# Shorter start-up of the first batch: the first row turns, their high and low parts, and the order of weight loads and first projections

A Trainium2 kernel in raw Bass, reviewed for correctness before it was run.

## The reference

~~~python
import numpy as np
import jax
import jax.numpy as jnp
def _softmax(x, axis=-1):
    return jax.nn.softmax(x, axis=axis)
def _gelu(x):
    return jax.nn.gelu(x, approximate=True)
def _silu(x):
    return jax.nn.silu(x)
def _sigmoid(x):
    return jax.nn.sigmoid(x)
def _layernorm(x, axis=-1, eps=1e-05):
    m = jnp.mean(x, axis=axis, keepdims=True)
    v = jnp.var(x, axis=axis, keepdims=True)
    return (x - m) / jnp.sqrt(v + eps)
def _scatter_add(tgt, idx, src, axis=0):
    return tgt.at[idx].add(src)
def _segment_sum(src, seg, n):
    return jax.ops.segment_sum(src, seg, n)
kernel_name = 'mk_adaln_d1_jaxref_r4_e501ff'
def setup_inputs(seed: int=0):
    np.random.seed(seed)
    _w = jnp.asarray
    def _L0_attn_setup():
        import jax, jax.numpy as jnp
        import numpy as np
        N_HEAD = 16
        key = jax.random.key(seed)
        k1, k2, k3 = jax.random.split(key, 3)
        B, T, C = (4, 512, 512)
        x = jax.random.normal(k1, (B, T, C), dtype=jnp.float32)
        W_attn = jax.random.normal(k2, (3 * C, C), dtype=jnp.float32) * 0.02
        W_proj = jax.random.normal(k3, (C, C), dtype=jnp.float32) * 0.02
        return {'x': x, 'W_attn': W_attn, 'W_proj': W_proj}
    _L0_attn_in = _L0_attn_setup()
    def _L0_ffn_setup():
        import jax, jax.numpy as jnp
        import numpy as np
        B, P = (32, 64)
        DIMS = [512, 1024, 1024, 512]
        key = jax.random.key(seed)
        ks = jax.random.split(key, 7)
        def lin(k, fan_out, fan_in):
            s = 1.0 / np.sqrt(fan_in)
            return jax.random.uniform(k, (fan_out, fan_in), jnp.float32, -s, s)
        return {'classifier_input': jax.random.normal(ks[0], (B, P, DIMS[0]), jnp.float32), 'W1': lin(ks[1], DIMS[1], DIMS[0]), 'b1': jax.random.uniform(ks[2], (DIMS[1],), jnp.float32, -0.02, 0.02), 'W2': lin(ks[3], DIMS[2], DIMS[1]), 'b2': jax.random.uniform(ks[4], (DIMS[2],), jnp.float32, -0.02, 0.02), 'W3': lin(ks[5], DIMS[3], DIMS[2]), 'b3': jax.random.uniform(ks[6], (DIMS[3],), jnp.float32, -0.02, 0.02)}
    _L0_ffn_in = _L0_ffn_setup()
    _L0_c = _w((lambda *s: np.random.randn(*s).astype(np.float32) * 0.05)(8, 512))
    _L0_wmod = _w((lambda *s: np.random.randn(*s).astype(np.float32) * 0.05)(512, 6 * 512) * 512 ** (-0.5))
    _d = {'L0_attn_x': _L0_attn_in['x'], 'L0_attn_W_attn': _L0_attn_in['W_attn'], 'L0_attn_W_proj': _L0_attn_in['W_proj'], 'L0_ffn_W1': _L0_ffn_in['W1'], 'L0_ffn_b1': _L0_ffn_in['b1'], 'L0_ffn_W2': _L0_ffn_in['W2'], 'L0_ffn_b2': _L0_ffn_in['b2'], 'L0_ffn_W3': _L0_ffn_in['W3'], 'L0_ffn_b3': _L0_ffn_in['b3'], 'L0_c': _L0_c, 'L0_wmod': _L0_wmod}
    _x0 = _d['L0_attn_x']
    _d['L0_attn_x'] = jax.random.normal(jax.random.fold_in(jax.random.key(seed), 1), (8, 512, 512), dtype=_x0.dtype)
    del _x0
    return _d
def reference(L0_attn_x, L0_attn_W_attn, L0_attn_W_proj, L0_ffn_W1, L0_ffn_b1, L0_ffn_W2, L0_ffn_b2, L0_ffn_W3, L0_ffn_b3, L0_c, L0_wmod):
    def _L0_attn_ref(x, W_attn, W_proj):
        import jax, jax.numpy as jnp
        import numpy as np
        N_HEAD = 16
        B, T, C = x.shape
        H = N_HEAD
        d = C // H
        qkv = jnp.einsum('btc,fc->btf', x, W_attn)
        q, k, v = jnp.split(qkv, 3, axis=-1)
        q = q.reshape(B, T, H, d).transpose(0, 2, 1, 3)
        k = k.reshape(B, T, H, d).transpose(0, 2, 1, 3)
        v = v.reshape(B, T, H, d).transpose(0, 2, 1, 3)
        att = jnp.einsum('bhqd,bhkd->bhqk', q, k)
        causal = jnp.tril(jnp.ones((T, T), dtype=bool))
        att = jnp.where(causal, att, -jnp.inf)
        att = jax.nn.softmax(att / jnp.sqrt(jnp.asarray(d, att.dtype)), axis=-1)
        out = jnp.einsum('bhqk,bhkd->bhqd', att, v)
        out = out.transpose(0, 2, 1, 3).reshape(B, T, C)
        return jnp.einsum('btc,oc->bto', out, W_proj)
    def _L0_ffn_ref(classifier_input, W1, b1, W2, b2, W3, b3):
        import jax, jax.numpy as jnp
        import numpy as np
        B, P = (32, 64)
        DIMS = [512, 1024, 1024, 512]
        x = classifier_input
        x = jax.nn.relu(jnp.einsum('bpd,hd->bph', x, W1) + b1)
        x = jax.nn.relu(jnp.einsum('bpd,hd->bph', x, W2) + b2)
        out = jnp.einsum('bpd,od->bpo', x, W3) + b3
        return out
    x = L0_attn_x
    mod = (_silu(L0_c) @ L0_wmod).reshape(L0_c.shape[0], 6, 1, -1)
    sa, ca, ga, sb, cb, gb = (mod[:, 0], mod[:, 1], mod[:, 2], mod[:, 3], mod[:, 4], mod[:, 5])
    ga = (2 * (ga >= 0) - 1) * jnp.maximum(jnp.abs(ga), 0.25)
    gb = (2 * (gb >= 0) - 1) * jnp.maximum(jnp.abs(gb), 0.25)
    h = _layernorm(x, axis=-1) * (1 + ca) + sa
    x = x + ga * _L0_attn_ref(h, L0_attn_W_attn, L0_attn_W_proj)
    h = _layernorm(x, axis=-1) * (1 + cb) + sb
    x = x + gb * _L0_ffn_ref(h, L0_ffn_W1, L0_ffn_b1, L0_ffn_W2, L0_ffn_b2, L0_ffn_W3, L0_ffn_b3)
    return x
_drawn_inputs = setup_inputs
def setup_inputs(seed=0):
    import zlib
    import numpy as np
    out = dict(_drawn_inputs(seed))
    spreads = {}
    factors = {'L0_attn_W_attn': 8.0,
     'L0_attn_W_proj': 8.0,
     'L0_ffn_W1': 10.56,
     'L0_ffn_b1': 64.0,
     'L0_ffn_b2': 64.0,
     'L0_ffn_b3': 63.723,
     'L0_ffn_W2': 2.973}
    for name, (base, spread) in spreads.items():
        noise = np.random.default_rng([zlib.crc32(name.encode()), seed]).standard_normal(out[name].shape)
        drawn = base * np.exp(spread * noise) if base else spread * noise
        out[name] = jnp.asarray(drawn.astype(out[name].dtype))
    for name, factor in factors.items():
        out[name] = (out[name] * factor).astype(out[name].dtype)
    return out
~~~

## The kernel before

This version passed the check below.

Parts that the change does not touch are left out, as marked.

~~~python
from contextlib import ExitStack
import concourse.bass as bass
from concourse import mybir
F32 = mybir.dt.float32
F32R = mybir.dt.float32r
F16 = mybir.dt.float16
BF16 = mybir.dt.bfloat16
ALU = mybir.AluOpType
ACT = mybir.ActivationFunctionType
AX = mybir.AxisListType
P = 128
B, T, C = 8, 512, 512
H, D = 16, 32
F = 1024
NC_ = C // P
NF = F // P
NT = T // P
PAIRS = H // 2
GROUPS = H // 4
UNITS = 5
SOFTMAX_SCALE = float(D) ** -0.5
P_SHIFT = 12 * 0.6931471805599453
MASKED = -1e30
EPS = 1e-5
GATE_FLOOR = 0.25
VW = 3 * D + 1
TERMS = ((0, 0), (0, 1), (1, 0))
# ... lines 28 to 32 left out
class Memory:
    def __init__(self, nc, ctx):
        self.nc, self.ctx = nc, ctx
    def sb(self, name, shape, dt=F32):
        return self.ctx.enter_context(self.nc.sbuf_tensor(name, shape, dt))
    def banks(self, name, n):
        return [self.ctx.enter_context(self.nc.psum_tensor(f"{name}{i}", [P, 512], F32)) for i in range(n)]
    def sem(self, name):
        return self.ctx.enter_context(self.nc.semaphore(name))
# ... lines 42 to 49 left out
SHIFT, SCALE, GATE = range(3)
MOD_LOADS = [(3 * s + j, j) for s in range(2) for j in (SHIFT, SCALE)] + [(3 * s + GATE, s) for s in range(2)]
W_BLOCK = 2 * P
W_ORDER = [0, C, 2 * C, W_BLOCK, C + W_BLOCK, 2 * C + W_BLOCK]
BY_QUERY = ((0, 0, 3, 0), (1, 0, 2, 0), (1, 0, 0, 384), (2, 1, 3, 0), (3, 1, 2, 0), (3, 1, 0, 384),
            (4, 0, 1, 0), (4, 1, 1, 256))
BY_KEY = ((0, 0, 0, 0), (1, 0, 3, 0), (1, 0, 1, 128), (2, 1, 0, 0), (3, 1, 3, 0), (3, 1, 1, 128),
          (4, 0, 2, 0), (4, 1, 2, 256))
LO_ON_POOL = (0, 1, 3, 4)
LO_ON_DVE = (2,)
# ... lines 60 to 71 left out
TURN, QK, V = "turn", "qk", "v"
def qk(f):
    return [(QK, f, c) for c in range(NC_)]
def values(g, t):
    return [(V, g, t, i) for i in range(2)]
NEXT_FROM = 4
SEQUENCE = [(TURN, c) for c in range(NC_)] + qk(0) + qk(1) + qk(2) + qk(3) + values(0, 0) + values(0, 1) \
    + values(0, 2) + qk(4) + values(0, 3) + qk(5) + qk(6) + qk(7) \
    + values(1, 0) + values(1, 1) + values(1, 2) + values(1, 3)
SECOND_STATS_AT = [(1, 0, 3), (1, 1, 0), (1, 1, 1), (1, 1, 3)]
SECOND_NORM_AT = [(1, 2, 3), (1, 3, 0), (1, 3, 1), (1, 3, 3)]
STATS_AT = [(2, 7, 1), (2, 7, 3), (1, 0, 1), (1, 0, 3)]
NORM_AT = [(1, 1, 1), (1, 1, 3), (1, 3, 1), (1, 3, 3)]
PER_SLOT = (4, 6, 6, 6, 6, 6, 7, 7)
TURN_AT = (2, 3, 3, 4)
CARRIED_AT = (0, 0, 1, 1)
SLOT_ORDER = [(NEXT_FROM + i) % PAIRS for i in range(PAIRS)]
WORK = {p: [[] for _ in range(UNITS)] for p in SLOT_ORDER}
# ... lines 90 to 92 left out
CARRIED = [[item for item, at in zip(SEQUENCE[sum(PER_SLOT):], CARRIED_AT) if at == u] for u in range(UNITS)]
assert sum(PER_SLOT) + len(CARRIED_AT) == len(SEQUENCE)
def last_item(item):
    return item[0] == TURN or item[-1] == (NC_ - 1 if item[0] == QK else 1)
def row_step(at, second, b, p, u):
    for ahead in (1, 2):
# ... lines 99 to 102 left out
def unit_of(item):
    return item if item[0] == TURN else item[:-1]
ORDER = [unit_of(i) for i in SEQUENCE if last_item(i)]
LIN = len(ORDER)
assert LIN % 2 == 0
def layer_program(nc, mem, x, wqkv_t, c_t, wmod, ident, mod_cols, attn_dram, gate_dram, y_dram, y2_dram, x2_dram,
# ... lines 109 to 150 left out
        prob_hi = amem.sb("prob_hi", [P, 2, UNITS, 512], F16)
        prob_lo = amem.sb("prob_lo", [P, 2, UNITS, 512], F16)
        o_sum = amem.sb("o_sum", [P, 2, NT, 2, D])
        o_rcp = amem.sb("o_rcp", [P, 2, NT, 2, 1])
        o = amem.sb("o_rows", [P, 2, NT, P])
        score_bank, key_bank, lin_bank = amem.banks("score", 2), amem.banks("key_score", 2), amem.banks("lin", 2)
        o_bank, turn_bank = amem.banks("o_bank", 1)[0], amem.banks("turn", 1)[0]
    c_in, gates_out = mem.sem("c_in"), mem.sem("gates_out")
    raw_in = [mem.sem(f"raw_in{k}") for k in range(len(W_ORDER))]
    wm_in = [mem.sem(f"wm_in{j}") for j in range(2)]
    pool_step, exp_done, silu_step, mod_mm, mod_row, mod_turned, mod_taken, gate_row, gate_step, w_hi, w_lo = (
        mem.sem(n) for n in ("pool_step", "exp_done", "silu_step", "mod_mm", "mod_row", "mod_turned", "mod_taken",
                             "gate_row", "gate_step", "w_hi", "w_lo"))
    wm_gate_in = mem.sem("wm_gate_in")
    x_in = [mem.sem(f"x_in{t}") for t in range(NT)]
    aggr_done, var_ready, rstd_ready, x_norm, mod_ready = (
        mem.sem(n) for n in ("aggr_done", "var_ready", "rstd_ready", "x_norm", "mod_ready"))
    lin_done, lin_act, lin_taken, h_low = (mem.sem(n) for n in ("lin_done", "lin_act", "lin_taken", "h_low"))
    v_mid_ready, v_split = (mem.sem(n) for n in ("v_mid_ready", "v_split"))
    stack_in = [mem.sem(f"stack_in{g}") for g in range(GROUPS)]
    first_stack_in = [mem.sem(f"first_stack_in{j}") for j in range(4)]
    score_done, score_taken, max_hi, turn_done, turn_taken = (
        mem.sem(n) for n in ("score_done", "score_taken", "max_hi", "turn_done", "turn_taken"))
    max_in = [mem.sem(f"max_in{p}") for p in range(PAIRS)]
    key_done, prob_ready, lo_dve, lo_pool, pv_done, o_taken, o_scaled, consts, ones_ready = (
        mem.sem(n) for n in ("key_done", "prob_ready", "lo_dve", "lo_pool", "pv_done", "o_taken", "o_scaled",
                             "consts", "ones_ready"))
    o_out = [mem.sem(f"o_out{g}") for g in range(2)]
    LIN_CREDITS, SCORE_CREDITS, KEY_CREDITS, PV_CREDITS, SCALED_CREDITS, V_CREDITS = 2, 2, 2, 4, 2, 2
    O_CREDITS = 1
    STACK_DMAS = 3 * 4
    MOD_STEPS, GATE_STEPS = 2, 8
    WARM_UP = 16
    V_UNITS = 2 * NT
    def lin_no(n, unit):
        return LIN * n + ORDER.index(unit)
    def w_block(tile, k):
# ... lines 188 to 196 left out
    def load_mod(engine, i):
        column, half = MOD_LOADS[i]
        dst, arrived = (wm[:, half], wm_in[half]) if i < 4 else (wm_gate[:], wm_gate_in)
        engine.dma_start(dst, wmod.rearrange("(c p) n -> p c n", p=P)[:, :, column * C:(column + 1) * C])\
            .then_inc(arrived, 16)
    def lin_bank_of(unit):
        return lin_bank[ORDER.index(unit) % 2]
    def turn_bank_of(n, c):
        return score_bank[c - 2] if n == 0 and c >= 2 else lin_bank_of((TURN, c))
    def full_of(n, c):
        return o[:, c - 2].rearrange("p t n -> p (t n)") if n == 0 and c >= 2 else full[:, c % 2, :]
    def v_no(n, g, t):
# ... lines 209 to 232 left out
    TAIL = 4
# ... lines 234 to 241 left out
    class Released:
        def query_key_weights(self, engine):
            engine.wait_ge(lin_done, lin_no(B - 1, (QK, 2 * GROUPS - 1)) + 1)
        def unit_reached(self, engine, p, u):
            if p < PAIRS:
# ... lines 247 to 249 left out
        def projections(self, engine):
            engine.wait_ge(lin_done, LIN * B)
        def projections_taken(self, engine):
            engine.wait_ge(lin_taken, LIN_CREDITS + LIN * B)
        def query_key_parts(self, engine):
            for g in range(GROUPS):
                engine.wait_ge(stack_in[g], 16 * STACK_DMAS * B)
        def value_rest(self, engine):
            engine.wait_ge(v_split, V_CREDITS + V_UNITS * B)
        def key_scores(self, engine, pair):
            engine.wait_ge(key_done, unit_no(B - 1, pair, UNITS))
        def low_probabilities(self, engine):
            engine.wait_ge(lo_dve, len(LO_ON_DVE) * (PAIRS * B + 1))
# ... lines 263 to 282 left out
    with nc.Block() as block:
        @block.sync
        def _(sp):
# ... lines 286 to 288 left out
            def load_stack(n, g):
                sp.wait_ge(lin_taken, LIN_CREDITS + lin_no(n, (QK, 2 * g + 1)) + 1)
                if n == 0 and g == 0:
                    sp.sem_inc(stack_in[0], 16 * STACK_DMAS)
                    for j in range(4):
                        for block_row in range(3):
                            load_rows(g, block_row, j, first_stack_in[j])
                    return
                if n == 0 and g == 3:
                    sp.wait_ge(gates_out, 16)
                for block_row in range(3):
                    for j in range(4):
                        load_rows(g, block_row, j, stack_in[g])
            def load_rows(g, block_row, j, arrived):
                q_part, k_part = ((0, 0), (1, 0), (0, 1))[block_row]
                src = f32(qk_parts[32 * j:32 * j + 32, g % 2, :, :, :]).rearrange("p s l n -> p (s l) n")
                step = 2 + k_part - q_part
                sp.dma_start(f32(stack[g][32 * block_row:32 * block_row + 32, :, j, :]),
                             src[:, q_part:q_part + step + 1:step, :]).then_inc(arrived, 16)
            def after_item(n, item):
                if item[0] == QK and item[1] % 2 and last_item(item):
                    load_stack(n, item[1] // 2)
            for g in range(2):
                sp.sem_inc(o_out[g], 16)
            load_x(0)
            for k, first in enumerate(W_ORDER):
                sp.dma_start(w_block(raw, k), wqkv_t.rearrange("(c p) n -> p c n", p=P)[:, :, first:first + W_BLOCK])\
                    .then_inc(raw_in[k], 16)
            for half in range(2):
                sp.wait_ge(mod_mm, half + 1)
                load_mod(sp, 2 + half)
            load_mod(sp, 4)
            for item in before_first():
                after_item(0, item)
            def slot(b, p, first, more):
                if first and p == 0:
                    wait_apart(sp, lin_done, lin_no(b, (TURN, NC_ - 1)) + 1, (o_out[0], 16))
                    load_x(b + 1)
                if p == NEXT_FROM + 1 and b + 2 < B:
                    wait_apart(sp, lin_done, lin_no(b + 1, (TURN, NC_ - 1)) + 1, (o_out[0], 16))
                    load_x(b + 2)
                for u in range(UNITS):
                    if first and (p, u) == (3, 0):
# ... lines 332 to 353 left out
        def _(pool):
# ... lines 355 to 358 left out
            nc.gpsimd.memset(mask_kq[:], 0.0).then_inc(pool_step, 1)
            pool.wait_ge(consts, 1)
            pool.wait_ge(pool_step, 4)
            for m in (ident, ident_bf):
                nc.gpsimd.affine_select(out=m[:], in_=m[:], compare_op=ALU.not_equal, fill=1.0, base=0,
# ... lines 364 to 366 left out
            nc.gpsimd.affine_select(out=mask_kq[:], in_=mask_kq[:], compare_op=ALU.is_ge, fill=MASKED, base=0,
                                    pattern=[[1, P]], channel_multiplier=-1).then_inc(pool_step, 1)
            pool.sem_inc(lo_pool, len(LO_ON_POOL))
            pool.sem_inc(o_scaled, SCALED_CREDITS)
            def ones(g):
                pool.wait_ge(ones_ready, g + 1)
                nc.gpsimd.memset(f32(stack[g][3 * D:3 * D + 2, 1, :, :]), 1.0).then_inc(ones_ready, 1)
            def inverse_deviation(n):
                pool.wait_ge(var_ready, n + 1)
                nc.gpsimd.tensor_tensor(rstd[:], var_eps[:], minus_half[:], ALU.pow).then_inc(rstd_ready, 1)
            nc.gpsimd.memset(v[:, :, :, 3 * D:VW], 1.0).then_inc(ones_ready, 1)
            ones(0)
            pool.wait_ge(ones_ready, 2)
            inverse_deviation(0)
            def low_part(n, item):
                if item[0] == TURN:
                    c = item[1]
                    pool.wait_ge(lin_taken, LIN_CREDITS + lin_no(n, item) + 1)
                    nc.gpsimd.tensor_tensor(h[:, 1, c, :], full_of(n, c), f32(h[:, 0, c, :]), ALU.subtract)\
                        .then_inc(h_low, 1)
                if item[0] != V or not last_item(item):
                    return
                g, t = item[1:3]
                hs = slice(g * H // 2, (g + 1) * H // 2)
                rest = full[:, ORDER.index((V, g, t)) % 2, 0:C // 2].rearrange("p (h d) -> p h d", d=D)
                pool.wait_ge(v_mid_ready, v_no(n, g, t) + 1)
                nc.gpsimd.tensor_tensor(v[:, t, hs, 0:D], rest, v[:, t, hs, 2 * D:3 * D], ALU.subtract)\
                    .then_inc(v_split, 1)
            for item in before_first():
                low_part(0, item)
            pool.wait_ge(h_low, NC_)
            pool.wait_ge(v_split, V_CREDITS + sum(item[0] == V and last_item(item) for item in before_first()))
            ones(1)
            pool.wait_ge(ones_ready, 3)
            def values_until(p):
                return V_CREDITS + sum(item[0] == V and last_item(item)
                                       for item in before_first() + [i for q in range(p) for s in WORK[q] for i in s])
            def slot(b, p, first, more):
                if first and p == 1:
                    pool.wait_ge(w_lo, len(W_ORDER))
                    pool.wait_ge(v_split, values_until(1))
                    ones(2)
                    pool.wait_ge(ones_ready, 4)
                if first and p == 4:
                    pool.wait_ge(mod_mm, 6)
                    pool.wait_ge(gates_out, 16)
                    pool.wait_ge(v_split, values_until(4))
                    pool.wait_ge(lo_pool, 3 * len(LO_ON_POOL))
                    ones(3)
                    pool.wait_ge(ones_ready, 1 + GROUPS)
                for u in range(UNITS):
                    key = behind(b, p, 2, first)
                    if key and u in LO_ON_POOL:
                        pool.wait_ge(prob_ready, KEY_CREDITS + unit_no(*key, u) + 1)
                        nc.gpsimd.tensor_tensor(prob_lo[:, key[1] % 2, u, :], prob[:, u, :],
                                                prob_hi[:, key[1] % 2, u, :], ALU.subtract).then_inc(lo_pool, 1)
                    done = behind(b, p, 4, first)
                    if u == 0 and done:
                        n, q = done
                        pool.wait_ge(o_taken, O_CREDITS + H * n + 2 * q + 2)
                        g = q // 2
                        if q % 2 == 0:
                            pool.wait_ge(o_out[g % 2], 16 + 16 * (GROUPS // 2 * n + g // 2))
                        nc.gpsimd.tensor_tensor(
                            o[:, g % 2, :, q % 2 * 2 * D:(q % 2 + 1) * 2 * D].rearrange("p t (h d) -> p t h d", h=2),
# ... lines 432 to 437 left out
                    if not more:
                        early(p, u)
            early, mlp_rest = mlp_pool(pool)
            over_batches(pool, slot)
            mlp_rest()
        @block.scalar
        def _(act):
            act.dma_start(cc[:], c_t.rearrange("(c p) b -> p c b", p=P)).then_inc(c_in, 16)
            for i in range(2):
                load_mod(act, i)
            act.sem_inc(prob_ready, KEY_CREDITS)
            act.sem_inc(turn_taken, 1)
            act.sem_inc(max_in[PAIRS - 1], 32)
            def modulate(n, c):
                if c == 0:
# ... lines 453 to 455 left out
                elif n:
                    act.wait_ge(h_low, NC_ * n + c - 1)
                nc.scalar.activation(full_of(n, c), turn_bank_of(n, c)[:], ACT.Identity,
                                     scale=mod_now[:, NC_ + c:NC_ + c + 1], bias=mod_now[:, c:c + 1])\
                    .then_inc(lin_act, 1)
            def qk_hi(f):
                nc.scalar.copy(qk_parts[:, f // 2 % 2, f % 2, 0, :], lin_bank_of((QK, f))[:]).then_inc(lin_act, 1)
            def v_high_parts(n, g, t):
                def heads(ap):
                    return ap.rearrange("p (h d) -> p h d", d=D)
                hs = slice(g * H // 2, (g + 1) * H // 2)
                nc.scalar.copy(v[:, t, hs, D:2 * D], heads(lin_bank_of((V, g, t))[:, 0:C // 2])).then_inc(lin_act, 1)
                act.wait_ge(lin_taken, LIN_CREDITS + lin_no(n, (V, g, t)) + 1)
                nc.scalar.copy(v[:, t, hs, 2 * D:3 * D], heads(full[:, ORDER.index((V, g, t)) % 2, 0:C // 2]))\
                    .then_inc(v_mid_ready, 1)
            def after_item(n, item, very_first=False):
                if not last_item(item):
                    return
                unit = unit_of(item)
                if item[0] == QK and item[1] % 2 == 0 and not (very_first and item[1] < 4):
                    g = item[1] // 2
                    act.wait_ge(stack_in[(g - 2) % GROUPS], 16 * STACK_DMAS * (n + 1 if g >= 2 else n))
                    if n == 0 and g == 2:
                        for j in range(4):
                            act.wait_ge(first_stack_in[j], 16 * 3)
                act.wait_ge(lin_done, lin_no(n, unit) + 1)
                if item[0] == TURN:
                    modulate(n, item[1])
                elif item[0] == QK:
                    qk_hi(item[1])
                else:
                    v_high_parts(n, item[1], item[2])
            def weights_high(k):
                act.wait_ge(raw_in[k], 16)
                nc.scalar.copy(w_part(0, k), w_block(raw, k)).then_inc(w_hi, 1)
            act.wait_ge(c_in, 16)
            nc.scalar.activation(silu[:], cc[:], ACT.Exp, scale=-1.0).then_inc(exp_done, 1)
            def take_row(s, j):
                act.wait_ge(mod_mm, 2 * s + j + 1)
                nc.scalar.copy(mod_rows[:, s, j], key_bank[j][0:B, :]).then_inc(mod_row, 1)
            def take_gate(g):
                act.wait_ge(mod_mm, 4 + g + 1)
                act.wait_ge(w_lo, len(W_ORDER))
                nc.scalar.copy(gates[:, g], (key_bank[0], o_bank)[g][0:B, :]).then_inc(gate_row, 1)
            for j in range(2):
                take_row(0, j)
            weights_high(0)
            for item in before_first():
                after_item(0, item, very_first=True)
                if item == (TURN, 1):
                    weights_high(1)
                if item == (TURN, NC_ - 1):
                    weights_high(2)
                if item == (QK, 1, NC_ - 1):
                    for k in range(3, len(W_ORDER)):
                        weights_high(k)
            def slot(b, p, first, more):
                if first and p == 2:
                    act.wait_ge(mod_turned, 2)
                for u in range(UNITS):
                    if first and p == 0 and u in (2, 4):
                        take_row(1, u // 2 - 1)
                    if first and (p, u) == (1, 2):
                        take_gate(0)
                        load_mod(act, 5)
                    if first and (p, u) == (2, 3):
                        take_gate(1)
                    key = behind(b, p, 2, first)
# ... lines 524 to 551 left out
        def _(dve):
            dve.sem_inc(lin_taken, LIN_CREDITS)
            dve.sem_inc(v_split, V_CREDITS)
            dve.sem_inc(score_taken, SCORE_CREDITS)
            dve.sem_inc(lo_dve, len(LO_ON_DVE))
            dve.sem_inc(o_taken, O_CREDITS)
            def row_stats(n, tiles):
                for t in tiles:
# ... lines 560 to 574 left out
            def h_high(n, c):
                nc.vector.tensor_scalar(h[:, 0, c, :], turn_bank_of(n, c)[:], mod_now[:, NC_ + c:NC_ + c + 1],
                                        mod_now[:, c:c + 1], ALU.mult, ALU.add).then_inc(lin_taken, 1)
            def qk_lo(f):
                nc.vector.tensor_tensor(qk_parts[:, f // 2 % 2, f % 2, 1, :], lin_bank_of((QK, f))[:],
                                        f32(qk_parts[:, f // 2 % 2, f % 2, 0, :]), ALU.subtract).then_inc(lin_taken, 1)
            def heads(ap):
                return ap.rearrange("p (h d) -> p h d", d=D)
            def v_rest(n, g, t):
                hs = slice(g * H // 2, (g + 1) * H // 2)
                before = v_before(g, t)
                if before:
                    dve.wait_ge(v_split, V_CREDITS + V_UNITS * n + before)
                rest = heads(full[:, ORDER.index((V, g, t)) % 2, 0:C // 2])
                nc.vector.tensor_tensor(rest, heads(lin_bank_of((V, g, t))[:, 0:C // 2]), v[:, t, hs, D:2 * D],
                                        ALU.subtract).then_inc(lin_taken, 1)
            def after_item(n, item):
                if not last_item(item):
                    return
                if item[0] == TURN:
                    dve.wait_ge(lin_act, lin_no(n, item) + 1)
                    h_high(n, item[1])
                    return
                dve.wait_ge(lin_act, lin_no(n, unit_of(item)) + 1)
                if item[0] == QK:
                    qk_lo(item[1])
                else:
                    v_rest(n, item[1], item[2])
            def weights_low(k):
                dve.wait_ge(w_hi, k + 1)
                nc.vector.tensor_tensor(w_part(1, k), w_block(raw, k), f32(w_part(0, k)),
                                        ALU.subtract).then_inc(w_lo, 1)
            def take_columns(s):
                dve.wait_ge(mod_turned, s + 1)
                at = s * 2 * NC_ * B
                made = o_bank[:, at:at + 2 * NC_ * B].rearrange("p (j b) -> p j b", b=B)
                nc.vector.tensor_copy(mod_cols[:, s, 0:NC_, :], made[:, 0:NC_]).then_inc(mod_taken, 1)
                nc.vector.tensor_scalar_add(mod_cols[:, s, NC_:2 * NC_, :], made[:, NC_:2 * NC_], 1.0)\
                    .then_inc(mod_taken, 1)
            def gate_part(g, i):
                made = 4 * g
                if i == 0:
                    dve.wait_ge(gate_row, g + 1)
                    nc.vector.tensor_scalar(sign[:, g], gates[:, g], 0.0, 0.5, ALU.is_ge, ALU.subtract)\
                        .then_inc(gate_step, 1)
                elif i == 1:
                    dve.wait_ge(gate_step, made + 1)
                    nc.vector.tensor_tensor(gates[:, g], gates[:, g], sign[:, g], ALU.mult).then_inc(gate_step, 1)
                elif i == 2:
                    dve.wait_ge(gate_step, made + 2)
                    nc.vector.tensor_scalar(gates[:, g], gates[:, g], GATE_FLOOR / 2, 4.0, ALU.max, ALU.mult)\
                        .then_inc(gate_step, 1)
                else:
                    dve.wait_ge(gate_step, made + 3)
                    nc.vector.tensor_tensor(gates[:, g], gates[:, g], sign[:, g], ALU.mult).then_inc(gate_step, 1)
            dve.wait_ge(exp_done, 1)
            nc.vector.tensor_scalar_add(silu[:], silu[:], 1.0).then_inc(silu_step, 1)
            dve.wait_ge(silu_step, 1)
            nc.vector.reciprocal(silu[:], silu[:]).then_inc(silu_step, 1)
            dve.wait_ge(silu_step, 2)
            nc.vector.tensor_tensor(silu[:], silu[:], cc[:], ALU.mult).then_inc(silu_step, 1)
            row_stats(0, range(NT))
            variance(0)
            normalise(0, range(NT))
            take_columns(0)
            dve.wait_ge(mod_taken, 2)
            take_mod(0)
            weights_low(0)
            for item in before_first():
                after_item(0, item)
                if item == (TURN, 1):
                    weights_low(1)
                if item == (QK, 1, NC_ - 1):
                    weights_low(2)
            weights_low(3)
            def gather_output(n, q, hh):
                dve.wait_ge(pv_done, PV_CREDITS + H * n + 2 * q + hh + 1)
                if hh == 0:
                    dve.wait_ge(o_scaled, PAIRS * n + q + 1)
                parts = o_bank[:, 0:NT * VW].rearrange("p (t w) -> p t w", t=NT)
                nc.vector.tensor_reduce(o_sum[:, q % 2, :, hh, :],
                                        parts[:, :, 0:3 * D].rearrange("p t (k d) -> p t d k", k=3),
                                        axis=AX.X, op=ALU.add)
                nc.vector.reciprocal(o_rcp[:, q % 2, :, hh, :], parts[:, :, 3 * D:VW]).then_inc(o_taken, 1)
            def slot(b, p, first, more):
                for u in range(UNITS):
                    if first and p == 0 and u in (1, 3):
                        weights_low(4 + u // 2)
                    if first and (p, u) == (2, 0):
                        take_columns(1)
# ... lines 665 to 707 left out
                        n, t = rows_of
                        normalise(n, (t,))
                    if not more:
                        early(p, u)
            early, mlp_rest = mlp_dve(dve)
            over_batches(dve, slot)
            mlp_rest()
        @block.tensor
        def _(pe):
            def turn(n, c):
                if c == 0:
                    pe.wait_ge(x_norm, NT * (n + 1))
                bank = turn_bank_of(n, c)
                for t in range(NT):
                    mm = nc.tensor.transpose(bank[:, t * P:(t + 1) * P], xt[:, t, c * P:(c + 1) * P], ident[:])
                return mm
            def qk_terms(n, f, c):
                if f == 0:
                    pe.wait_ge(h_low, NC_ * n + c + 1)
                if isinstance(n, int) and n == 0 and c == 0:
                    pe.wait_ge(w_lo, w_ready(f))
                at = (f % 2) * C + (f // 2) * P
                for k, (wl, hl) in enumerate(TERMS):
                    mm = nc.tensor.matmul(lin_bank_of((QK, f))[:], wqk[:, wl, c, at:at + P], h[:, hl, c, :],
                                          start=(c == 0 and k == 0), stop=(c == NC_ - 1 and k == 2))
                return mm
            def v_terms(n, g, t, i):
                at = g * C // 2
                if isinstance(n, int) and n == 0 and i == 0:
                    pe.wait_ge(w_lo, 1 + W_ORDER.index(2 * C + at))
                for c in (2 * i, 2 * i + 1):
                    for k, (wl, hl) in enumerate(TERMS):
                        mm = nc.tensor.matmul(lin_bank_of((V, g, t))[:, 0:C // 2], h[:, hl, c, t * P:(t + 1) * P],
                                              wv[:, wl, c, at:at + C // 2],
                                              start=(c == 0 and k == 0), stop=(c == NC_ - 1 and k == 2))
                return mm
            def do_item(n, item):
                if n == 0 and item in (qk(0)[0], qk(1)[0]):
                    pe.wait_ge(lin_taken, LIN_CREDITS + item[1] + 1)
                elif (item[0] == TURN or item[-1] == 0) and not (n == 0 and item[0] == TURN):
                    pe.wait_ge(lin_taken, lin_no(n, unit_of(item)) + 1)
                if item[0] == TURN:
                    mm = turn(n, item[1])
                elif item[0] == QK:
                    mm = qk_terms(n, item[1], item[2])
                else:
                    mm = v_terms(n, *item[1:])
                if last_item(item):
                    mm.then_inc(lin_done, 1)
            def warm_up():
                for _ in range(WARM_UP):
                    nc.tensor.matmul(score_bank[0][:], ident_bf[:], ident_bf[:].unsqueeze(1).broadcast_to([P, NT, P]),
                                     start=True, stop=True)
            def condition_row(bank, weights):
                for c in range(NC_):
                    mm = nc.tensor.matmul(bank[0:B, :], silu[:, c, :], weights[:, c, :],
                                          start=(c == 0), stop=(c == NC_ - 1))
                mm.then_inc(mod_mm, 1)
            def mod_row_of(s, j):
                pe.wait_ge(wm_in[j], 16 * (s + 1))
                if s:
                    pe.wait_ge(mod_row, j + 1)
# ... lines 770 to 775 left out
                        mm = nc.tensor.transpose(o_bank[:, at:at + B], mod_rows[:, s, j, block * P:(block + 1) * P],
                                                 ident[0:B, 0:B])
                mm.then_inc(mod_turned, 1)
            def gate_row_of(g):
                pe.wait_ge(wm_gate_in, 16 * (g + 1))
                if g == 0:
                    pe.wait_ge(mod_row, 3)
                else:
                    pe.wait_ge(mod_taken, 2 * MOD_STEPS)
                condition_row((key_bank[0], o_bank)[g], wm_gate)
            pe.sem_inc(pv_done, PV_CREDITS)
            pe.wait_ge(pool_step, 8)
            warm_up()
            pe.wait_ge(silu_step, 3)
            for j in (SHIFT, SCALE):
                mod_row_of(0, j)
            first_items = before_first()
            first_items[NC_:3 * NC_] = [item for pair in zip(qk(0), qk(1)) for item in pair]
            for item in first_items:
                do_item(0, item)
                if item == (TURN, 1):
                    mod_columns(0)
            def masks(b, p, u, key):
                if p < PAIRS:
                    bank = score_bank[(UNITS * p + u) % 2]
                    pe.wait_ge(score_taken, unit_no(b, p, u) + 1)
                    nc.tensor.matmul(diagonals(bank, u, False), ident_bf[:], mask_for(mask_qk, u),
                                     start=True, stop=False, skip_group_check=True)
                if key:
                    bank = key_bank[(UNITS * key[1] + u) % 2]
                    pe.wait_ge(prob_ready, unit_no(*key, u) + 1)
                    nc.tensor.matmul(diagonals(bank, u, True), ident_bf[:], mask_for(mask_kq, u),
                                     start=True, stop=False, skip_group_check=True)
            def scores_by_query(b, p, u):
                bank = score_bank[(UNITS * p + u) % 2]
# ... lines 811 to 891 left out
HB = T // 2
END_OF_LAYERS = 10240
EXPAND, MIDDLE, CONTRACT = range(3)
CHUNKS = 3 * B
STEPS = 7
K_TILES, M_TILES, BANKS = (2, 4, 4), (4, 4, 2), (2, 2, 1)
SUMS = ("a", "b", "e", "a", "b", "e", "b")
FRESH = (True, True, True, False, True, True, False)
BLOCKS = ((0, 0), (0, 1), (1, 0), (1, 1))
C11, C12, C21, C22 = range(4)
RAW_OPS = {0: 0, 3: 2, 6: 3}
TEMP_OPS = {4: 0, 5: 1}
MADE_OPS = {0: C11, 3: C21, 5: C22}
SUM_OPS = (2, 4, 1, 6)
# ... lines 906 to 925 left out
RELU_ORDER = (C11, C22, C21, C12)
def relu_no(n, block, m):
    return 16 * n + 4 * RELU_ORDER.index(block) + m
TURNED, PROJ, ROWS = "turned", "proj", "rows"
AUX_AT = {(0, 3): [(PROJ, 1, 2)], (1, 3): [(PROJ, 1, 3)],
# ... lines 931 to 935 left out
AUX_FIRST = [(TURNED, 0, i) for i in range(4)] + [(PROJ, 0, i) for i in range(4)] + [(TURNED, 1, i) for i in range(4)] \
    + [(ROWS, 0, i) for i in range(4)] + [(PROJ, 1, 0), (PROJ, 1, 1)]
AUX = AUX_FIRST + [item for k in range(B) for s in range(STEPS) for m in range(4) for item in aux_at(k, s, m)]
AUX_NO = {item: i for i, item in enumerate(AUX)}
W_NEED = [("proj", 0), ("proj", 1)] + [(EXPAND, s) for s in range(STEPS)] \
    + [(MIDDLE, s, half) for s in (4, 0, 1, 2, 3, 6, 5) for half in range(2)] + [(CONTRACT, s) for s in range(STEPS)]
W_NO = {item: i for i, item in enumerate(W_NEED)}
# ... lines 943 to 947 left out
def mlp(nc, mem, x, attn_dram, gate_dram, y_dram, y2_dram, x2_dram, wproj_t, w1_t, w2_t, w3_t, b1_c, b2_c, b3, ident,
        mod_cols, out, stats, mean_var, var_eps, rstd, minus_half, b1_cols, b2_cols, shift, released):
    middle_ctx, contract_ctx = ExitStack(), ExitStack()
    with middle_ctx:
        mmem = Memory(nc, middle_ctx)
        w2_pairs = {s: twins(mmem, f"w2_{s}", [P, 2, 4, 512]) for s in (1, 5, 2, 0, 4, 3, 6)}
        w2_whole, w2 = ({s: pair[i] for s, pair in w2_pairs.items()} for i in range(2))
        s3, s2, s4 = (mmem.sb(f"y_sum{i}", [P, 2, 512]) for i in (3, 2, 4))
        gb_row = mmem.sb("gate_mlp_row", [P, C])
# ... lines 957 to 961 left out
    with contract_ctx:
# ... lines 963 to 968 left out
        gb = cmem.sb("gate_mlp", [P, 2, C])
        w3_whole, w3 = ({s: pair[i] for s, pair in w3_pairs.items()} for i in range(2))
    wproj_whole, wproj = twins(mem, "wproj", [P, 2, NC_, C])
    xn = mem.sb("norm_tiles", [P, NT, C])
# ... lines 973 to 976 left out
    gated = mem.sb("gated", [P, 2, C])
    w1_whole, w1 = zip(*(twins(mem, f"w1_{s}", [P, 2, 2, 512]) for s in range(STEPS)))
    mem.sb("end_of_layers", [P, END_OF_LAYERS // 4])
    with ExitStack() as first_ctx:
# ... lines 981 to 991 left out
    made = (c11, u2, u3, p1)
    ring_whole, ring = zip(*(twins(mem, f"op{i}", [P, 2, 4, HB]) for i in range(3)))
    with ExitStack() as seventh_ctx:
        seventh_op = twins(Memory(nc, seventh_ctx), "late_op6", [P, 2, 4, HB])
    temp = [mem.sb(f"op_sum{i}", [P, 4, HB]) for i in range(2)]
    second_op, third_op = ((ring_whole[i], ring[i]) for i in (1, 2))
    late_whole, late = zip(first_op, second_op, third_op, fourth_op, fifth_op, sixth_op, seventh_op)
    w3_raw = late_whole[0][:, 0]
    acc = {name: mem.banks(f"sum_{name}", 2) for name in "ab"}
# ... lines 1001 to 1069 left out
    def sync_side(sp):
# ... lines 1071 to 1324 left out
        return early, rest
    def pool_side(pool):
        def inverse_deviation(k):
            pool.wait_ge(var_ready, k + 1)
            nc.gpsimd.tensor_tensor(rstd[:], var_eps[:], minus_half[:], ALU.pow).then_inc(rstd_ready, 1)
        def early(p, u):
# ... lines 1331 to 2147 left out
def kernel(L0_attn_x, L0_attn_W_attn, L0_attn_W_proj, L0_ffn_W1, L0_ffn_b1, L0_ffn_W2, L0_ffn_b2, L0_ffn_W3,
# ... lines 2149 to 2161 left out
    ins = {k: nc.dram_tensor(k, a.shape, mybir.dt.from_np(a.dtype), kind="ExternalInput").ap()
           for k, a in arrays.items()}
    attn_dram = nc.dram_tensor("attn_dram", (B, T, C), F32, kind="Internal").ap()
    gate_dram = nc.dram_tensor("gate_dram", (B, 2 * C), F32, kind="Internal").ap()
    y_dram = nc.dram_tensor("y_dram", (B, 4, P, 2 * T), F32, kind="Internal").ap()
    y2_dram = nc.dram_tensor("y2_dram", (B, STEPS, P, 2 * T), F32, kind="Internal").ap()
    x2_dram = nc.dram_tensor("x2_dram", (B, T, C), F32, kind="Internal").ap()
    out = nc.dram_tensor("out", (B, T, C), F32, kind="ExternalOutput").ap()
# ... lines 2170 to 2173 left out
~~~

## The change

The change shortens the path to the first query/key projection. In batch 0 the Vector engine makes the high part of the modulated rows straight from the turned bank, beside the Scalar engine's full-precision copy, and the four low parts are shared between Pool (even chunks) and Vector (odd chunks) through a new semaphore `first_low`. Weight loads queue behind the modulation weights, weight splitting moves into earlier gaps, and the first QK matmuls, already interleaved by chunk, now take chunks 2 and 3 of QK0 before those of QK1. Later batches keep the old protocol, and Pool tops `h_low` up to its old total.

~~~diff
--- before.py
+++ after.py
@@ -164,9 +164,10 @@
     wm_gate_in = mem.sem("wm_gate_in")
     x_in = [mem.sem(f"x_in{t}") for t in range(NT)]
     aggr_done, var_ready, rstd_ready, x_norm, mod_ready = (
         mem.sem(n) for n in ("aggr_done", "var_ready", "rstd_ready", "x_norm", "mod_ready"))
-    lin_done, lin_act, lin_taken, h_low = (mem.sem(n) for n in ("lin_done", "lin_act", "lin_taken", "h_low"))
+    lin_done, lin_act, lin_taken, h_low, first_low = (
+        mem.sem(n) for n in ("lin_done", "lin_act", "lin_taken", "h_low", "first_low"))
     v_mid_ready, v_split = (mem.sem(n) for n in ("v_mid_ready", "v_split"))
     stack_in = [mem.sem(f"stack_in{g}") for g in range(GROUPS)]
     first_stack_in = [mem.sem(f"first_stack_in{j}") for j in range(4)]
     score_done, score_taken, max_hi, turn_done, turn_taken = (
@@ -310,8 +311,9 @@
                     load_stack(n, item[1] // 2)
             for g in range(2):
                 sp.sem_inc(o_out[g], 16)
             load_x(0)
+            sp.wait_ge(wm_in[1], 16)
             for k, first in enumerate(W_ORDER):
                 sp.dma_start(w_block(raw, k), wqkv_t.rearrange("(c p) n -> p c n", p=P)[:, :, first:first + W_BLOCK])\
                     .then_inc(raw_in[k], 16)
             for half in range(2):
@@ -380,8 +382,12 @@
             inverse_deviation(0)
             def low_part(n, item):
                 if item[0] == TURN:
                     c = item[1]
+                    if n == 0 and c % 2:
+                        return
+                    if n == 0:
+                        pool.wait_ge(lin_act, lin_no(n, item) + 1)
                     pool.wait_ge(lin_taken, LIN_CREDITS + lin_no(n, item) + 1)
                     nc.gpsimd.tensor_tensor(h[:, 1, c, :], full_of(n, c), f32(h[:, 0, c, :]), ALU.subtract)\
                         .then_inc(h_low, 1)
                 if item[0] != V or not last_item(item):
@@ -393,8 +399,11 @@
                 nc.gpsimd.tensor_tensor(v[:, t, hs, 0:D], rest, v[:, t, hs, 2 * D:3 * D], ALU.subtract)\
                     .then_inc(v_split, 1)
             for item in before_first():
                 low_part(0, item)
+            pool.wait_ge(h_low, NC_ // 2)
+            pool.wait_ge(first_low, NC_ // 2)
+            pool.sem_inc(h_low, NC_ // 2)
             pool.wait_ge(h_low, NC_)
             pool.wait_ge(v_split, V_CREDITS + sum(item[0] == V and last_item(item) for item in before_first()))
             ones(1)
             pool.wait_ge(ones_ready, 3)
@@ -498,13 +507,11 @@
                 act.wait_ge(w_lo, len(W_ORDER))
                 nc.scalar.copy(gates[:, g], (key_bank[0], o_bank)[g][0:B, :]).then_inc(gate_row, 1)
             for j in range(2):
                 take_row(0, j)
-            weights_high(0)
+                weights_high(j)
             for item in before_first():
                 after_item(0, item, very_first=True)
-                if item == (TURN, 1):
-                    weights_high(1)
                 if item == (TURN, NC_ - 1):
                     weights_high(2)
                 if item == (QK, 1, NC_ - 1):
                     for k in range(3, len(W_ORDER)):
@@ -591,16 +598,24 @@
             def after_item(n, item):
                 if not last_item(item):
                     return
                 if item[0] == TURN:
-                    dve.wait_ge(lin_act, lin_no(n, item) + 1)
+                    if n:
+                        dve.wait_ge(lin_act, lin_no(n, item) + 1)
+                    else:
+                        dve.wait_ge(lin_done, lin_no(n, item) + 1)
                     h_high(n, item[1])
                     return
                 dve.wait_ge(lin_act, lin_no(n, unit_of(item)) + 1)
                 if item[0] == QK:
                     qk_lo(item[1])
                 else:
                     v_rest(n, item[1], item[2])
+            def first_low_part(c):
+                dve.wait_ge(lin_act, lin_no(0, (TURN, c)) + 1)
+                dve.wait_ge(lin_taken, LIN_CREDITS + lin_no(0, (TURN, c)) + 1)
+                nc.vector.tensor_tensor(h[:, 1, c, :], full_of(0, c), f32(h[:, 0, c, :]), ALU.subtract)\
+                    .then_inc(first_low, 1)
             def weights_low(k):
                 dve.wait_ge(w_hi, k + 1)
                 nc.vector.tensor_tensor(w_part(1, k), w_block(raw, k), f32(w_part(0, k)),
                                         ALU.subtract).then_inc(w_lo, 1)
@@ -635,16 +650,18 @@
             nc.vector.tensor_tensor(silu[:], silu[:], cc[:], ALU.mult).then_inc(silu_step, 1)
             row_stats(0, range(NT))
             variance(0)
             normalise(0, range(NT))
+            weights_low(0)
             take_columns(0)
             dve.wait_ge(mod_taken, 2)
             take_mod(0)
-            weights_low(0)
             for item in before_first():
                 after_item(0, item)
                 if item == (TURN, 1):
                     weights_low(1)
+                if item[0] == TURN and item[1] % 2:
+                    first_low_part(item[1])
                 if item == (QK, 1, NC_ - 1):
                     weights_low(2)
             weights_low(3)
             def gather_output(n, q, hh):
@@ -721,10 +738,12 @@
                 for t in range(NT):
                     mm = nc.tensor.transpose(bank[:, t * P:(t + 1) * P], xt[:, t, c * P:(c + 1) * P], ident[:])
                 return mm
             def qk_terms(n, f, c):
-                if f == 0:
+                if f == 0 and n:
                     pe.wait_ge(h_low, NC_ * n + c + 1)
+                elif f == 0:
+                    pe.wait_ge((h_low, first_low)[c % 2], c // 2 + 1)
                 if isinstance(n, int) and n == 0 and c == 0:
                     pe.wait_ge(w_lo, w_ready(f))
                 at = (f % 2) * C + (f // 2) * P
                 for k, (wl, hl) in enumerate(TERMS):
@@ -743,8 +762,9 @@
                 return mm
             def do_item(n, item):
                 if n == 0 and item in (qk(0)[0], qk(1)[0]):
                     pe.wait_ge(lin_taken, LIN_CREDITS + item[1] + 1)
+                    pe.wait_ge(lin_act, item[1] + 1)
                 elif (item[0] == TURN or item[-1] == 0) and not (n == 0 and item[0] == TURN):
                     pe.wait_ge(lin_taken, lin_no(n, unit_of(item)) + 1)
                 if item[0] == TURN:
                     mm = turn(n, item[1])
@@ -789,9 +809,9 @@
             pe.wait_ge(silu_step, 3)
             for j in (SHIFT, SCALE):
                 mod_row_of(0, j)
             first_items = before_first()
-            first_items[NC_:3 * NC_] = [item for pair in zip(qk(0), qk(1)) for item in pair]
+            first_items[NC_:3 * NC_] = [(QK, f, c) for half in ((0,), (1,), (2, 3)) for f in (0, 1) for c in half]
             for item in first_items:
                 do_item(0, item)
                 if item == (TURN, 1):
                     mod_columns(0)
~~~

## The check

The check is the build for the chip, then a run in the instruction-level simulator with its race detector on. The run must end, and the outputs must be finite and agree with the reference within bounds. The ways it can end:

A. it passes
B. a data race: two accesses to the same memory (SBUF, PSUM or DRAM) that nothing orders, a PSUM bank conflict among them
C. a semaphore race: a wait that different increments can meet, or an increment or clear that is not ordered with a wait and can change what the wait sees
D. deadlock or hang: instructions wait on each other for ever, whether the build finds the cycle, the simulator stops, or the run times out
E. NaN or inf turns up in an output or on the way
F. wrong values: finite, but they differ from the reference by more than the check allows
G. a read of memory that was never written or still holds another tile's data, or an access out of bounds
H. the build refuses the kernel: no space, an operand or instruction that the hardware rules do not allow, or a check of the builder such as low-precision accumulation
I. the chip stops the program with an error

## The review, before the run

With `LIN` = 20, units TURN 0..3 are 0..3, QK0 is 4 and QK1 is 5. `lin_taken` starts at 2.

**`h_low` and `first_low`.** Pool increments `h_low` for c = 0 and 2. DVE increments `first_low` for c = 1 and 3. PE waits `(h_low, first_low)[c % 2]` for `c // 2 + 1`, which gives 1, 1, 2, 2. Pool waits for both semaphores at 2 before `pool.sem_inc(h_low, NC_ // 2)`, so the top-up cannot satisfy PE's wait for 2 early. Batch 0 still ends at 4, so `NC_ * n + c + 1` and ACT's `NC_ * n + c - 1` still hold. Safe.

**Low-part inputs.** Pool waits `lin_act` ≥ c+1 (ACT's `full_of`) and `lin_taken` ≥ c+3 (DVE's `h[:, 0, c]`). `first_low_part` waits for the same two, including its own engine's `h_high`. Safe.

**Bank reuse.** QK0 and QK1 overwrite `lin_bank[0]` and `lin_bank[1]` after `lin_taken` ≥ 3, 4 and the new `lin_act` ≥ 1, 2. TURN 2 and 3 sit in `score_bank`. Both readers of those banks are covered by PE's waits `h_low` ≥ 2 and `first_low` ≥ 2. Safe.

**`full` and `o` reuse.** V(0,0) and V(0,1) rewrite `full` only after PE has waited for chunks 0 and 1. `o[:, 1]` is now read by DVE, and Pool waits for `first_low` before it goes on. Safe.

**PE order.** The new list is (0,0),(1,0),(0,1),(1,1),(0,2),(0,3),(1,2),(1,3): eight items in an eight-item slice. Last items stay QK0 then QK1, so `lin_done` numbering holds. Each QK1 chunk follows the QK0 chunk whose wait covers it.

**Deadlock.** SP's `wm_in[1]` ≥ 16 is met by ACT's load, issued at the head of its program. `weights_high(0)` and `weights_high(1)` need only `raw_in`. `weights_low(0)` needs `w_hi` ≥ 1, which does not depend on `take_columns`. QK1 needs `w_lo` ≥ 2, from DVE after TURN 1. No cycle found.

**`mod_now`, the place that deserves the least trust.** `h_high` reads `mod_now` as per-partition scalars, and `take_mod(0)` writes it on the same engine. Formerly `h_high` waited `lin_act` ≥ 1. ACT's activation reads `mod_now` too, so that wait presumably carried `mod_ready`. Now DVE waits only `dve.wait_ge(lin_done, lin_no(n, item) + 1)`.

PE's turn 0 depends on `x_norm`, and PE runs TURN 0 and TURN 1 before `mod_columns(0)`. So `lin_done` is already 2 when DVE leaves `take_columns(0)`, and the wait says nothing about `take_mod`. Moving `weights_low(0)` away also makes `h_high(0, 0)` the next DVE instruction.

The Trainium skill's VectorE page says that a `[P,1]` result of `tensor_reduce` used as the next DVE op's scalar operand is read stale with no semaphore between. This kernel waits for its own DVE writes elsewhere (`silu_step`, `gate_step`, `mod_taken`). Chunks 0 and 1 are exposed. Chunk 2 follows `first_low_part(1)`, whose `lin_act` ≥ 2 covers it. A self-wait or an explicit drain inside the unseen body of `take_mod` would close this.

**Two readers of one PSUM bank.** ACT's `modulate(0, c)` and DVE's `h_high(0, c)` now read the same `turn_bank_of(0, c)` with no order between them. Both become ready at about the same time for c = 0. The old `lin_act` wait kept them apart. The skill's PSUM page reports that ACT and DVE reads of one bank and quadrant collide. Whether the simulator's detector counts two reads is not visible here. If it does, this is the same class of failure.

**Shapes and numerics.** `full_of(0, 3)` is [128, 512], like `h[:, 1, c, :]`. DVE does the same subtraction Pool did, and `qk_lo` already does a like one on DVE. No new SBUF is taken, and there is one more semaphore.

Chances: A 0.24, B 0.64, C 0.04, D 0.03, E 0.01, F 0.02, G 0.01, H 0.01, I 0.00.

Forecast: B

## The result

The version failed with a data race.

~~~text
RaceCondition: Single-core race (core 0)
READ(mod_now) without proper synchronization with prior op WRITE(mod_now) which is DVE instruction #20, but this READ is only synchronized with DVE instructions through #19.
Prior Instruction I-5717 : DVE TensorCopy wait:S[mod_taken]>=2 out=[dt.float32@mod_now_set:[[8, 128], [1, 8]]] in=[dt.float32@mod_cols_set:[[128, 128], [8, 8]]]  update:S[mod_ready]++1
Current Instruction I-5719 : DVE TensorScalarPtr wait:S[lin_done]>=1 out=[dt.float32r@h_parts_set:[[4096, 128], [1, 512]]] in=[dt.float32@lin0_set:[[512, 128], [1, 512]], dt.float32@mod_now_set+4:[[8, 128], [1, 1]], dt.float32@mod_now_set:[[8, 128], [1, 1]]] op0=AluOpType.mult reverse0=False op1=AluOpType.add reverse1=False apply_transpose=False is_tensor_scalar_addr=False is_scalar_tensor_tensor=False is_tensor_tensor_scan=False negate_second_output=False  update:S[lin_taken]++1
~~~

## The repair

A later version passed the same check. Against the failing version:

~~~diff
--- before.py
+++ after.py
@@ -379,20 +379,18 @@
             nc.gpsimd.memset(v[:, :, :, 3 * D:VW], 1.0).then_inc(ones_ready, 1)
             ones(0)
             pool.wait_ge(ones_ready, 2)
             inverse_deviation(0)
             def low_part(n, item):
                 if item[0] == TURN:
                     c = item[1]
                     if n == 0 and c % 2:
                         return
-                    if n == 0:
-                        pool.wait_ge(lin_act, lin_no(n, item) + 1)
                     pool.wait_ge(lin_taken, LIN_CREDITS + lin_no(n, item) + 1)
                     nc.gpsimd.tensor_tensor(h[:, 1, c, :], full_of(n, c), f32(h[:, 0, c, :]), ALU.subtract)\
                         .then_inc(h_low, 1)
                 if item[0] != V or not last_item(item):
                     return
                 g, t = item[1:3]
                 hs = slice(g * H // 2, (g + 1) * H // 2)
                 rest = full[:, ORDER.index((V, g, t)) % 2, 0:C // 2].rearrange("p (h d) -> p h d", d=D)
                 pool.wait_ge(v_mid_ready, v_no(n, g, t) + 1)
@@ -593,31 +591,27 @@
                 if before:
                     dve.wait_ge(v_split, V_CREDITS + V_UNITS * n + before)
                 rest = heads(full[:, ORDER.index((V, g, t)) % 2, 0:C // 2])
                 nc.vector.tensor_tensor(rest, heads(lin_bank_of((V, g, t))[:, 0:C // 2]), v[:, t, hs, D:2 * D],
                                         ALU.subtract).then_inc(lin_taken, 1)
             def after_item(n, item):
                 if not last_item(item):
                     return
                 if item[0] == TURN:
-                    if n:
-                        dve.wait_ge(lin_act, lin_no(n, item) + 1)
-                    else:
-                        dve.wait_ge(lin_done, lin_no(n, item) + 1)
+                    dve.wait_ge(lin_act, lin_no(n, item) + 1)
                     h_high(n, item[1])
                     return
                 dve.wait_ge(lin_act, lin_no(n, unit_of(item)) + 1)
                 if item[0] == QK:
                     qk_lo(item[1])
                 else:
                     v_rest(n, item[1], item[2])
             def first_low_part(c):
-                dve.wait_ge(lin_act, lin_no(0, (TURN, c)) + 1)
                 dve.wait_ge(lin_taken, LIN_CREDITS + lin_no(0, (TURN, c)) + 1)
                 nc.vector.tensor_tensor(h[:, 1, c, :], full_of(0, c), f32(h[:, 0, c, :]), ALU.subtract)\
                     .then_inc(first_low, 1)
             def weights_low(k):
                 dve.wait_ge(w_hi, k + 1)
                 nc.vector.tensor_tensor(w_part(1, k), w_block(raw, k), f32(w_part(0, k)),
                                         ALU.subtract).then_inc(w_lo, 1)
             def take_columns(s):
                 dve.wait_ge(mod_turned, s + 1)
@@ -757,19 +751,18 @@
                 for c in (2 * i, 2 * i + 1):
                     for k, (wl, hl) in enumerate(TERMS):
                         mm = nc.tensor.matmul(lin_bank_of((V, g, t))[:, 0:C // 2], h[:, hl, c, t * P:(t + 1) * P],
                                               wv[:, wl, c, at:at + C // 2],
                                               start=(c == 0 and k == 0), stop=(c == NC_ - 1 and k == 2))
                 return mm
             def do_item(n, item):
                 if n == 0 and item in (qk(0)[0], qk(1)[0]):
                     pe.wait_ge(lin_taken, LIN_CREDITS + item[1] + 1)
-                    pe.wait_ge(lin_act, item[1] + 1)
                 elif (item[0] == TURN or item[-1] == 0) and not (n == 0 and item[0] == TURN):
                     pe.wait_ge(lin_taken, lin_no(n, unit_of(item)) + 1)
                 if item[0] == TURN:
                     mm = turn(n, item[1])
                 elif item[0] == QK:
                     mm = qk_terms(n, item[1], item[2])
                 else:
                     mm = v_terms(n, *item[1:])
                 if last_item(item):
~~~

## Which parts matter

Each of these was run through the same check:

- only the part of the repair at lines 388 to 389 (from `if n == 0:`) of the failing version: failed with a data race, as before
- only the part of the repair at lines 602 to 605 (from `if n:`) of the failing version: passed the check
- only the part of the repair at lines 614 to 614 (from `dve.wait_ge(lin_act, lin_no(0, (TURN, c)) + 1)`) of the failing version: failed with a data race, as before
- only the part of the repair at lines 766 to 766 (from `pe.wait_ge(lin_act, item[1] + 1)`) of the failing version: failed with a data race, as before

## Why

The message names both sides. The write of `mod_now` is a DVE TensorCopy with `wait:S[mod_taken]>=2` and `update:S[mod_ready]++1`. The read is a DVE TensorScalarPtr with `wait:S[lin_done]>=1`. It reads `lin0_set` and takes `mod_now_set+4` and `mod_now_set` as its two scalars.

That read is `h_high(0, 0)`. `lin_no(0, (TURN, 0)) + 1` is 1, `turn_bank_of(0, 0)` is `lin_bank[0]`, and `NC_` is 4, so the scale column sits at offset 4. The write is the copy made by `take_mod(0)`, which stands after `dve.wait_ge(mod_taken, 2)`.

Writer and reader are on one engine, and program order there does not count as order for the detector. It says the read is known to follow DVE instructions only "through #19", while the write is #20. Being synchronised through #19 fits the `mod_taken` wait, which covers the two instructions of `take_columns(0)`. Nothing after the copy moves that knowledge forward.

The new wait cannot move it. `dve.wait_ge(lin_done, lin_no(n, item) + 1)` waits on PE. In PE's code, TURN 0 and TURN 1 stand before `mod_columns(0)`. DVE passes `dve.wait_ge(mod_turned, s + 1)` only after `mod_columns(0)`. So `lin_done` is already at least 2 before `take_mod(0)` begins, and a value that precedes the write cannot order a read after it.

The old wait, `dve.wait_ge(lin_act, lin_no(n, item) + 1)`, did two jobs. ACT's activation uses `mod_now` for `scale` and `bias`, and its completion raises `lin_act`. DVE waiting for it learned that ACT had finished, and through ACT that its own write had landed. ACT's own wait is in lines left out. The passing run with `lin_act` restored shows that the chain through ACT does order the write before the read.

**What the repair does.** The run with only lines 602 to 605 passed, so restoring the `lin_act` wait in batch 0 is what removes the fault. It is a real order and not a silencing: DVE starts after an engine that itself used `mod_now`. Its price is that batch 0 loses the parallel making of `full_of` and the high part. It also puts ACT's read of the bank before DVE's.

The other three deletions do not touch the fault. Removing `pool.wait_ge(lin_act, ...)`, the wait in `first_low_part`, or PE's `pe.wait_ge(lin_act, item[1] + 1)` each failed as before. Those waits became redundant once `lin_act` came back. `h_high` raises `lin_taken` after waiting for `lin_act`, so a wait on `lin_taken` again implies it. Without the restored wait, they carried a dependence that `lin_taken` no longer did.

**What stays open.** A DVE wait on `mod_ready` before the first `h_high` would aim at the reported pair and keep the parallelism; it was not run. It would leave ACT and DVE reading one PSUM bank unordered. Whether the detector objects to that pair is not settled, since it stopped at `mod_now` and the passing repair orders both. Chunk 1, with `lin_done` at 2, is exposed to the same fault by the code, but the tool reported only the first read.

## On a chip

It can do harm: the Trainium skill's VectorE page measured a [P,1] result of `tensor_reduce` read stale as the next DVE op's scalar operand with no semaphore between, and one intervening DVE op removes that; the writer here is a copy. Whether instruction I-5718, between the two reported, is such an op is not shown, so stale values are possible rather than certain. Apart from that, the skill's PSUM page says ACT and DVE reading one bank and quadrant together raise a collision error and mostly return wrong data, and the unordered `modulate(0, c)` and `h_high(0, c)` could overlap in that way.

## The review in hindsight

The review was right, and the tool named its pair. The deciding step was to ask what `lin_act` had carried besides the bank. It then checked that the replacement could not carry it: "So `lin_done` is already 2 when DVE leaves `take_columns(0)`, and the wait says nothing about `take_mod`."

It also limited the exposure to chunks 0 and 1 by counting the first later `lin_act` wait, the one in `first_low_part(1)`.

Its second suspicion, two engines reading one bank, was neither confirmed nor refuted by the run.

## What to carry to other kernels

When a wait is swapped for an earlier one to gain overlap, list every operand of the waiting instruction and ask which of them the old wait ordered, directly or through another engine; per-partition scalars are easy to overlook beside the bank being waited for. A write and a later read of the same bytes on the same VectorE queue still need a wait or an explicit drain between them, and a signal raised before the write cannot supply the order. Such a swap can also weaken what semaphores raised after it imply: here `lin_taken` stopped implying `lin_act`, which extra waits had to make up for.
